# A change to a kernel

A Trainium2 kernel in Tile. Each change is traced through the code before it is run; then its result is given, and at the end why.

## The inputs

The reference program's inputs, by name, type and shape:

~~~text
x: float32 [2, 2048, 512]
ctx_1024: float32 [2, 77, 512]
mask_BxS2_ff1: float32 [2, 77]
g_xattn: float32 [2]
g_ffn: float32 [2]
L0_xattn_Wq: float32 [512, 512]
L0_xattn_bq: float32 [512]
L0_xattn_Wk: float32 [512, 512]
L0_xattn_bk: float32 [512]
L0_xattn_Wv: float32 [512, 512]
L0_xattn_bv: float32 [512]
L0_xattn_Wo: float32 [512, 512]
L0_xattn_bo: float32 [512]
L0_ffn_rhs: float32 [512, 512]
L1_xattn_Wq: float32 [1024, 512]
L1_xattn_Wk: float32 [1024, 512]
L1_xattn_Wv: float32 [1024, 512]
L1_xattn_Wo: float32 [512, 1024]
L1_xattn_bo: float32 [512]
L1_ffn_prototypes: float32 [32, 512]
L1_ffn_B: float32 [32, 16, 512]
L1_ffn_A: float32 [32, 512, 16]
L1_ffn_bias: float32 [32, 512]
L1_ffn_temp: float32 []
~~~

## The kernel

This version passes the check below. Parts that the changes do not touch are left out, as marked.

~~~python
import math
from contextlib import ExitStack
import numpy as np
import concourse.bacc as bacc
import concourse.bass as bass
import concourse.tile as tile
from concourse import bass_isa, bass_utils, mybir
from concourse._compat import with_exitstack
F16 = mybir.dt.float16
F32 = mybir.dt.float32
I32 = mybir.dt.int32
AF = mybir.ActivationFunctionType
ALU = mybir.AluOpType
AX = mybir.AxisListType
PSUM = bass.MemoryType.PSUM
DRAM = bass.MemoryType.DRAM
P = 128
D = 512
NB = 2
T = 2048
S = 77
H = 16
FL = H * S
NBLK = 10
FLP = NBLK * P
LO = FLP - P
MID = LO + FLP - FL
NT = NB * T // P
TPB = T // P
NE = 32
EPS = 1e-5
MAGIC = 12582912.0
LN15 = 15.0 * math.log(2.0)
BIG = 32768.0
G1 = [(0, 6), (6, 12), (12, 16)]
def blk_heads(b):
    lo = b * P
    hi = min(lo + P, FL) - 1
    return lo // S, hi // S + 1
def blk_rows(b):
    return min(P, FL - b * P)
class Clock:
    HOP = 0.0
    slack, infl = 0.0, 1.0
    SAME = {"PE": 0.0, "DVE": 0.127, "ACT": 0.143, "POOL": 0.096, "DMA": 0.0}
    OTHER = {"PE": 0.2, "DVE": 0.15, "ACT": 0.15, "POOL": 0.09, "DMA": 0.0}
    def __init__(self):
        self.free = {e: [[0.0, 1e9]] for e in ("PE", "DVE", "ACT", "POOL", "PORT")}
        self.acc, self.end, self.prog, self.warm, self.floor, self.dmas = {}, 0.0, [], 3.4, 0.0, []
        self.ops, self.last, self.log = [], [], []
    @staticmethod
    def span(ap):
        d = list(ap.ap)
        size = 2 if ap.dtype == F16 else 4
        off, p0, p1 = ap.offset, 0, 1
        if ap.space != DRAM:
            row, n = d.pop(0)
            p0, off = divmod(off, row)
            p1 = p0 + n
        return ap.tensor.name, off * size, (off + sum((n - 1) * s for s, n in d) + 1) * size, p0, p1
    def busy(self, t):
        return max([a[4] for q in self.acc.get(t.tensor.name, ()) for a in q], default=0.0)
    def when(self, ap):
        n, lo, hi, p0, p1 = self.span(ap)
        return max([a[4] for q in self.acc.get(n, ()) for a in q if lo < a[1] and hi > a[0]], default=0.0)
# ... lines 66 to 79 left out
    def spans(self, me, reads, writes):
        rd, wr = [self.span(v) for v in reads], [self.span(v) for v in writes]
        return rd, [(wr[0][0], 0, 2048, 0, P)] if me == "PE" else wr
    def probe(self, stages, reads, writes):
        eng, cost, port = stages[0]
        t = self.ready(eng, *self.spans(eng, reads, writes))
        return self.fit(self.free, eng, t, cost, port)[1] + cost
# ... lines 87 to 100 left out
    def seek(gaps, t, cost):
        i = len(gaps) - 1
        while i and gaps[i - 1][1] >= t + cost:
            i -= 1
        while max(gaps[i][0], t) + cost > gaps[i][1]:
            i += 1
        return i, max(gaps[i][0], t)
    def fit(self, free, me, t, cost, port):
        while True:
            i, f = self.seek(free[me], t, cost)
            if not port:
                return [(me, i)], f
            j, g = self.seek(free["PORT"], f, cost)
            if g <= f:
                return [(me, i), ("PORT", j)], f
            t = g
    @staticmethod
    def take(gaps, i, first, cost):
        s, e = gaps[i]
        gaps[i : i + 1] = [g for g in ([s, first], [first + cost, e]) if g[1] - g[0] > 0.03]
# ... lines 121 to 167 left out
    def refine(self, rounds):
# ... lines 169 to 171 left out
        for i, (_, deps) in enumerate(self.ops):
# ... lines 173 to 177 left out
        for _ in range(rounds):
# ... lines 179 to 184 left out
        return best
    def add(self, fn, stages, reads, writes, order, alts=None):
        alts = [([(e, c * (1.0 if e == "PE" else self.infl), g) for e, c, g in s], late, f)
                for s, late, f in alts or [(stages, 0.0, fn)]]
# ... lines 189 to 195 left out
        else:
# ... lines 197 to 205 left out
            for g, k in at:
                self.take(self.free[g], k, first, cost)
                if len(self.free[g]) > 80:
                    del self.free[g][0]
            t = first + cost
        i = len(self.prog)
        for sp, w in [(s, False) for s in rd] + [(s, True) for s in wr]:
            q = self.acc.setdefault(sp[0], ([], []))
            if w:
                for k in range(2):
                    q[k][:] = [a for a in q[k] if not (sp[1] <= a[0] and a[1] <= sp[2] and sp[3] <= a[2] and a[3] <= sp[4])]
            q[0 if w else 1].append((*sp[1:], t, me, i))
        self.ops.append((alts, deps))
        self.last.append(t)
        self.end = max(self.end, t)
        self.prog.append((first, len(self.prog), fn, order, stages[0][:2]))
def _cols(ap):
    n = 1
    for s in ap.shape[1:]:
        n *= s
    return n
class Engine:
    def __init__(self, e, name, clock):
        self.e, self.name, self.clock = e, name, clock
    def __getattr__(self, op):
        f = getattr(self.e, op)
        def call(*a, **k):
            outs, ins = self.parts(a, k)
            self.clock.add(lambda: f(*a, **k), self.stages(op, outs, ins, ALU.pow in a), ins, outs, self.name)
        return call
    @staticmethod
    def parts(a, k):
        aps = [v for v in a if hasattr(v, "tensor")]
        kws = {n: v for n, v in k.items() if hasattr(v, "tensor")}
        outs = [kws.pop(n) for n in ("out", "accum_out") if n in kws]
        if "out" not in k and aps:
            outs.insert(0, aps.pop(0))
        return outs, aps + list(kws.values())
    def stages(self, op, outs, ins, power=False):
        o = outs[0]
        n = _cols(o)
        if "dma" in op:
            tr = "transpose" in op
            b = n * o.shape[0] * (2 if o.dtype == F16 else 4)
            return [("HWDGE", 0.62 if tr else 0.45, 0.65),
                    ("DMA", 0.875e-3 * n if tr else b / 360e3, 0.95 + self.clock.slack)]
        nm = self.name
        if nm == "PE":
            return [(nm, max((4 if ins[0].dtype == F32 else 1) * n * 0.4167e-3 + 0.0037, 0.027), 0.0)]
        ni = max([n] + [_cols(v) for v in ins])
        ptr = sum(1 for v in ins[1:] if _cols(v) == 1)
        ps = any(v.space == PSUM for v in ins)
        if nm == "ACT":
            return [(nm, 0.095 + ni * 0.833e-3 + 0.093 * (ptr + (len(outs) > 1)) - 0.045 * ps, 0.0)]
        inner = [v for v in ins if v.space != PSUM and _cols(v) > 1]
        if nm == "DVE":
            c, two = 1.04e-3, o.space != PSUM and not ps and n > 1
            fast = op in ("tensor_copy", "tensor_scalar")
            if fast and two:
                c = 0.52e-3
            if op == "memset":
                c = 0.52e-3 if o.dtype == F16 else 1.04e-3
            if op == "reciprocal":
                c = 6.25e-3
            port = (fast and two) or (op in ("tensor_tensor", "scalar_tensor_tensor") and len(inner) > 1)
            return [(nm, 0.08 + ni * c + 0.06 * ptr + 0.05 * ps, float(port))]
        if op == "partition_all_reduce":
            return [(nm, 0.6 + ni * 6.3e-3, 1.0)]
        bc = any(s == 0 for v in ins for s, _ in list(v.ap)[1:])
        c = (1.66e-3 if bc else 1.9e-3 if o.dtype == F16 else 2.08e-3) if op == "tensor_tensor" else (0.39e-3 if o.dtype == F16 else 0.86e-3) if op == "memset" else 0.9e-3
        b = 0.46 + 0.17 * n if power else 0.26
        return [(nm, b + ni * c, float(op != "memset"))]
def first_of(choices, *a):
    alts = []
    for e, op, late in choices:
        outs, ins = e.parts(a, {})
        st = e.stages(op, outs, ins)
        alts.append((st, late, lambda f=getattr(e.e, op): f(*a)))
    c = e.clock
    best = min(range(len(alts)), key=lambda i: c.probe(alts[i][0], ins, outs) + alts[i][1] * alts[i][0][0][1])
    st, late, fn = alts.pop(best)
    alts.insert(0, (st, late, fn))
    c.add(fn, st, ins, outs, choices[best][0].name, alts)
@with_exitstack
def flamingo(ctx: ExitStack, tc: tile.TileContext, I, out):
    nc = tc.nc
    opt = dict(first=(11, 10, 4, 4, 3),carve=('uuuu', 'utt'),bufs=(11, 12, 4, 5, 4, 2),pol=(9, 0, 0.2, 0, -0.5),pr=(10, 0, 5, 5, 0, 0, 0, 0),keep=5,bias=(1,0.6,1),win=-1,bonus=(0, 0, 0, -2),load='wk0 wv0 wk1_0 wq0 wk1_1 wo0 rhs wv1_1 wq1_1 wq1_0 wv1_0 wo1_0 wo1_1 At Bt',l1=1,res=(0, 1),ref=2,lat=(.05,.1,1),whole=(6,1,1,0,0))
    opt.update(I.get("_opt", {}))
    ck = Clock()
    ck.HOP, ck.slack, ck.infl = opt.get("lat", (0.18, 0.0, 1.0))
    V, SC, G, PE, SY = (Engine(e, n, ck) for e, n in (
        (nc.vector, "DVE"), (nc.scalar, "ACT"), (nc.gpsimd, "POOL"), (nc.tensor, "PE"), (nc.sync, "SP")))
    bias_ = opt.get("bias", (0.0, 0.0, 0.0))
    def tt(*a):
        first_of(((V, "tensor_tensor", bias_[0]), (G, "tensor_tensor", 0.0)), *a)
    def cpy(*a):
        first_of(((V, "tensor_copy", bias_[1]), (SC, "copy", 0.0)), *a)
    def zero(t):
        first_of(((V, "memset", bias_[2]), (G, "memset", 0.0)), t, 0.0)
    cp = ctx.enter_context(tc.tile_pool(name="cp", bufs=1))
    pp = ctx.enter_context(tc.tile_pool(name="pp", bufs=1))
    dr = ctx.enter_context(tc.tile_pool(name="dr", bufs=1, space=DRAM))
    psp = ctx.enter_context(tc.tile_pool(name="psp", bufs=1, space=PSUM))
    banks = [psp.tile([P, 512], F32, tag=f"bank{i}", name=f"bank{i}") for i in range(8)]
    dvb = banks.pop()
    def ct(name, shape, dt=F32):
        return cp.tile(shape, dt, tag=name, name=name)
    def mm(but=None):
        t = min((b for b in banks if b is not but), key=ck.busy)
        banks.remove(t)
        banks.append(t)
        return t
    slots = {}
    def slot_pool(tag, shape, dt, n):
        slots[tag] = {"free": [], "shape": shape, "dt": dt, "left": n, "n": 0}
    def acq(tag, keep=0):
        r = slots[tag]
        while r["left"] + len(r["free"]) <= keep:
            yield False
        if r["left"]:
            r["left"] -= 1
            r["n"] += 1
            t = cp.tile(r["shape"], r["dt"], tag=f"{tag}_{r['n']}", name=f"{tag}_{r['n']}")
            if tag == "pp":
                V.memset(t[:, FL:], 0.0)
            return t
        t = min(r["free"], key=ck.when)
        r["free"] = [q for q in r["free"] if q is not t]
        return t
    def rel(tag, t):
        slots[tag]["free"].append(t)
    def carve(t, tags):
        flat = t.rearrange("p a n -> p (a n)")
        o = 0
        for g in tags:
            g = {"u": "u", "E": "E", "p": "pp", "t": "pt"}[g]
            n = {"u": D, "E": FL, "pp": FLP // 2, "pt": FLP // 2}[g]
            v = flat[:, o : o + n]
            o += n
            if g == "pp":
                v = f16v(v)
                V.memset(v[:, FL:], 0.0)
            elif g == "pt":
                v = f16v(v).rearrange("p (a n) -> p a n", n=P)
            rel(g, v)
    def until(*names):
        while not all(sw.get(n) for n in names):
            yield False
    def f16v(t):
        return t.bitcast(F16)
    nx, nu, ne, npp, npt, nw = opt.get("bufs", (10, 17, 4, 4, 6, 4))
    n1 = opt.get("first", (10, 8, 4, 2, 2))
    for tag, shape, dt, n in (("x", [P, D], F32, n1[0]), ("u", [P, D], F32, n1[1]), ("E", [P, FL], F32, n1[2]),
                              ("pp", [P, FLP], F16, n1[3]), ("pt", [P, NBLK, P], F16, n1[4]),
                              ("W", [P, 4, D], F32, nw)):
        slot_pool(tag, shape, dt, n)
    def split(h, l, src, scale):
        SC.activation(h, src, AF.Copy, scale=scale)
        V.scalar_tensor_tensor(l, src, scale, h, ALU.mult, ALU.subtract)
    sw = {"l1": 0}
    done = {"x": 0, "L0": 0, "L1": 0}
    mhalf = ct("mhalf", [P, 2])
    V.memset(mhalf, -0.5)
    phalf = ct("phalf", [P, 2])
    V.memset(phalf, 0.5)
    magic = ct("magic", [P, 1])
    V.memset(magic, MAGIC)
    unmagic = ct("unmagic", [P, 1])
    V.memset(unmagic, -MAGIC)
    mx = ct("mx", [P, 18 + P])
    V.memset(mx, 0.0)
    ipad = pp.tile([P, 320], F16, tag="ipad", name="ipad")
    V.memset(ipad, 0.0)
    G.affine_select(out=ipad[:, 96:224], in_=ipad[:, 96:224], compare_op=ALU.not_equal, fill=1.0,
                    base=0, pattern=[[-1, P]], channel_multiplier=1)
    eye = pp.tile([P, P], F32, tag="eye", name="eye")
    V.tensor_copy(eye, ipad[:, 96:224])
    ctxT = pp.tile([P, 4, NB, S], F32, tag="ctxT", name="ctxT")
    SY.dma_start(out=ctxT, in_=I["ctxT"].rearrange("(k p) b s -> p k b s", p=P))
    cols = ct("cols", [P, 16])
    SY.dma_start(out=cols, in_=I["cols"])
    bq, bk, bv, bo1 = (cols[:, i : i + 4] for i in range(0, 16, 4))
    row = pp.tile([P, D + NB * S + 5], F32, tag="row", name="row")
    mk = row[:, D : D + NB * S].rearrange("p (b s) -> p b s", b=NB)
    gv = row[:, D + NB * S : D + NB * S + 4]
    tmpb = row[:, D + NB * S + 4 :]
    def absmax(c0, src):
        n = len(src.shape) - 1
        V.tensor_reduce(mx[: src.shape[0], c0 : c0 + 1], src, (AX.X, AX.XY, AX.XYZ)[n - 1],
                        ALU.max, apply_absolute_value=True)
    def norm2(c0, src, junk=None):
        n = _cols(src)
        j = None
        if junk is None:
            j = yield from acq("E")
            junk = f16v(j)
        jv = junk[: src.shape[0], :n]
        if len(src.shape) == 3:
            jv = jv.rearrange("p (a b) -> p a b", a=src.shape[1])
        c = mx[: src.shape[0], c0 : c0 + 1]
        SC.activation(jv, src, AF.Square, accum_out=c)
        G.tensor_tensor(c, c, phalf[: src.shape[0], :1], ALU.pow)
        if j is not None:
            rel("E", j)
        yield True
    def gmax(name, c0, c1):
        k = c1 - c0
        am = ct(name, [P, k])
        cb = ct(name + "_r", [8, P])
        ps = mm()
        PE.transpose(ps[:, :P], mx[:, c0 : c0 + P], eye)
        V.tensor_reduce(cb[:k, :1], ps[:k, :P], AX.X, ALU.max)
        V.tensor_copy(cb[:k, 1:], cb[:k, :1].broadcast_to([k, P - 1]))
        ps = mm()
        PE.transpose(ps[:, :k], cb[:k, :], eye[:k, :k])
        V.tensor_scalar(am, ps[:, :k], 1e-15, None, ALU.max)
        return am
    def pow2_of(name, am):
        k = am.shape[-1]
        e = ct(name + "_e", [P, k])
        V.tensor_scalar(e.bitcast(I32), am.bitcast(I32), 0x7F800000, None, ALU.bitwise_and)
        s = ct(name + "_s", [P, k])
        V.reciprocal(s, e)
        V.tensor_scalar(s, s, 8192.0, None, ALU.mult)
        return s
    def bound(name, am, add=None):
        t = ct(name, [P, 1])
        V.tensor_tensor(t, am[:, 1:2], am[:, 2:3], ALU.max)
        V.tensor_scalar(t, t, am[:, 0:1], 64.0, ALU.mult, ALU.mult)
        if add is not None:
            V.tensor_tensor(t, t, add, ALU.add)
        V.tensor_scalar(t, t, 1e-15, None, ALU.max)
        return pow2_of(name + "2", t)
    W = {}
    A = ct("A", [P, 4, 2, FL], F16)
    U = ct("U", [P, NBLK, 2, D], F16)
    BB = ct("BB", [P, 4, 2, D], F16)
    AA = ct("AA", [P, 4, 2, D], F16)
    Bh, Bl, Ah, Al = BB[:, :, 0], BB[:, :, 1], AA[:, :, 0], AA[:, :, 1]
    def w32(t):
        return t.bitcast(F32).rearrange("p (k n) -> p k n", k=4)
# ... lines 447 to 451 left out
    def loader():
        src = {"wk0": I["wk0T"], "wq0": I["wq0T"], "wv0": I["wv0T"], "wo0": I["wo0T"], "rhs": I["rhs"],
               "wk1_0": I["wk1T"][:, :512], "wk1_1": I["wk1T"][:, 512:],
               "wq1_0": I["wq1"][:512, :], "wq1_1": I["wq1"][512:, :],
               "wv1_0": I["wv1T"][:, :512], "wv1_1": I["wv1T"][:, 512:],
               "wo1_0": I["wo1T"][:512, :], "wo1_1": I["wo1T"][512:, :],
               "Bt": I["Bt"], "At": I["At"]}
        names = opt.get("load", "wk0 wq0 wv0 wo0 rhs wk1_0 wk1_1 wq1_0 wq1_1 wv1_0 wv1_1 wo1_0 wo1_1 Bt At").split()
        for i, n in enumerate(names):
            if all(q in ("wo1_0", "wo1_1", "Bt", "At") for q in names[i:]):
# ... lines 462 to 464 left out
            def at(k):
                q = slots[k]
                return 0.0 if q["left"] else min([ck.when(t) for t in q["free"]], default=1e9)
# ... lines 468 to 480 left out
    def early_over():
        while not sw.get("late") or len(slots["Wu"]["free"]) < 2:
            yield False
    def wget(n):
        while n not in W:
            yield False
        return W[n]
    def wrel(n):
        rel(wtag[n], W.pop(n))
    def proj(wt, evac):
        for m2 in range(2):
            ps = mm()
            for m in range(2):
                mo = 2 * m2 + m
                o = ps[:, m * NB * S : (m + 1) * NB * S]
                for k in range(4):
                    PE.matmul(o, wt[:, k, mo * P : (mo + 1) * P], ctxT[:, k].rearrange("p b s -> p (b s)"),
                              start=(k == 0), stop=(k == 3))
            evac(m2, ps)
            yield True
    def evac_bias(dst, bias):
        def f(m2, ps):
            for m in range(2):
                mo = 2 * m2 + m
                SC.activation(dst[:, mo, :], ps[:, m * NB * S : (m + 1) * NB * S], AF.Identity,
                              bias=bias[:, mo : mo + 1])
        return f
# ... lines 508 to 514 left out
    c0 = ct("c0", [P, 1])
    c1 = ct("c1", [P, 1])
    kf = pp.tile([P, 4, NB * S], F32, tag="kf", name="kf")
    vf = pp.tile([P, 4, NB * S], F32, tag="vf", name="vf")
    kst1_d = dr.tile([P, H, S], F16, tag="kst_d", name="kst_d")
    kb_d = dr.tile([2, H, S], F16, tag="kb_d", name="kb_d")
    v01_d = dr.tile([P, 2 * NBLK * 96], F16, tag="v0_d", name="v0_d")
    v0f1_d = dr.tile([P, D], F16, tag="v0f_d", name="v0f_d")
    A1_d = dr.tile([P, 8, FL], F16, tag="A_d", name="A_d")
    U1_d = dr.tile([4, 2, P, FLP], F16, tag="U_d", name="U_d")
    S_ = {}
# ... lines 526 to 533 left out
        hl = f16v(t)[:, : 8 * S].rearrange("p (a g s) -> p a g s", a=2, g=4)
# ... lines 535 to 543 left out
        ps2 = mm(), mm()
        bl = f16v(t)[:4, 8 * S + FL : 16 * S + FL].rearrange("p (a g s) -> p a g s", a=2, g=4)
        for g2, ps in enumerate(ps2):
# ... lines 547 to 560 left out
    def prepK():
        w = yield from wget("wk0")
        yield from proj(w, evac_bias(kf, bk))
        wrel("wk0")
        absmax(0, kf)
        yield True
        S_["K"] = pow2_of("sK", gmax("amK", 0, 1))
        yield from until("row")
        V.tensor_scalar(sKb, anyv, S_["K"], None, ALU.mult)
        sw["kf"] = True
        yield from build_k(0, kst)
        sw["k"] = True
# ... lines 573 to 612 left out
        for hl in range(2):
# ... lines 614 to 622 left out
                    V.scalar_tensor_tensor(vbd[r, :, c], src, S_["V"][r, :], vbd[r, :, c],
                                           ALU.mult, ALU.subtract)
# ... lines 625 to 642 left out
        h0, h1 = blk_heads(0)
# ... lines 644 to 680 left out
    def prepR():
# ... lines 682 to 684 left out
        yield True
        ps = mm()
        for k in range(4):
            PE.transpose(ps[:, k * P : (k + 1) * P], rmx[:, k * P : (k + 1) * P], eye)
        sc = ct("rsc", [P, 2, 4])
        V.tensor_reduce(sc[:, 0], ps.rearrange("p (k n) -> p k n", k=4), AX.X, ALU.max)
        V.tensor_scalar(sc[:, 0], sc[:, 0], 1e-12, 1.0 / 127.0, ALU.max, ALU.mult)
        V.reciprocal(sc[:, 1], sc[:, 0])
        yield True
        for i, dst in enumerate((rsb, rmx)):
            w = yield from acq("u")
            cpy(w.rearrange("p (k n) -> p k n", k=4), sc[:, i].unsqueeze(2).broadcast_to([P, 4, P]))
            ps = mm()
            for k in range(4):
                PE.transpose(ps[:, k * P : (k + 1) * P], w[:, k * P : (k + 1) * P], eye)
            cpy(dst, ps)
            rel("u", w)
            yield True
        for k in range(4):
            tt(rhs[:, k], rhs[:, k], rmx, ALU.mult)
            SC.activation(rhs[:, k], rhs[:, k], AF.Identity, bias=magic)
            V.tensor_scalar(rhs[:, k], rhs[:, k], MAGIC, -127.0, ALU.subtract, ALU.max)
            V.tensor_scalar(rq[:, k], rhs[:, k], 127.0, None, ALU.min)
            yield True
        wrel("rhs")
        rel("u", rmx)
        sw["R"] = True
    c3 = ct("c3", [P, 1])
    c4 = ct("c4", [P, 1])
    def heads_of(kt):
        return kt.rearrange("p (m r s) -> p m r s", m=8, r=2)
    def compact(name):
        return pp.tile([P, 8, S], F32, tag=name, name=name)
    def pairs():
        kt = yield from acq("E")
        zero(kt)
        return kt
    def evac_heads(kt, kc, i):
        def f(m2, ps):
            p4 = ps[:, : 4 * S].rearrange("p (m b s) -> p m b s", m=2, b=2)
            mo = 4 * i + 2 * m2
            for r in range(2):
                rs = slice(64 * r, 64 * r + 64)
                cpy(heads_of(kt)[rs, mo : mo + 2, r, :], p4[rs, :, 0, :])
            cpy(kc[:, mo : mo + 2, :], p4[:, :, 1, :])
        return f
    def norm_heads(c0, c1, kt, kc, junk=None):
        yield from norm2(c0, kt, junk)
        yield from norm2(c1, kc, junk)
        V.tensor_tensor(mx[:, c0 : c0 + 1], mx[:, c0 : c0 + 1], mx[:, c1 : c1 + 1], ALU.max)
    def fold(ps, wof, m, kt, h0, h1):
        for pr in range(h0 // 2, h1 // 2):
            PE.matmul(ps[:, (2 * pr - h0) * S : (2 * pr - h0 + 2) * S], wof(pr)[:, m * P : (m + 1) * P],
                      kt[:, 2 * pr * S : 2 * (pr + 1) * S], start=True, stop=True)
    def prepA():
        yield from wget("wk1_0")
        kt = yield from pairs()
        kc = compact("k1")
        for i in range(2):
            w = yield from wget(f"wk1_{i}")
            yield from proj(w, evac_heads(kt, kc, i))
            wrel(f"wk1_{i}")
        yield from norm_heads(4, 7, kt, kc, A[:, 0].rearrange("p a n -> p (a n)"))
        yield True
        wq1 = []
        for i in range(2):
            w = yield from wget(f"wq1_{i}")
            yield from norm2(5 + i, w, A[:, 1 + i].rearrange("p a n -> p (a n)"))
            wq1.append(w)
            yield True
        sA = bound("sA", gmax("am2", 4, 7))
        S_["A"], S_["k1"] = sA, kc
        V.reciprocal(c3, sA)
        V.tensor_scalar(c3, c3, 2.0 ** -14, None, ALU.mult)
        yield True
        for h0, h1 in G1:
            for ki in range(4):
                ps = mm()
                fold(ps, lambda pr: wq1[pr // 4][:, pr % 4, :], ki, kt, h0, h1)
                split(A[:, ki, 0, h0 * S : h1 * S], A[:, ki, 1, h0 * S : h1 * S], ps[:, : (h1 - h0) * S], sA)
                yield True
        rel("E", kt)
        wrel("wq1_0")
        wrel("wq1_1")
        sw["A"] = True
    def prepU():
        yield from wget("wv1_0")
        kt = yield from pairs()
        kc = compact("v1")
        for i in range(2):
            w = yield from wget(f"wv1_{i}")
            yield from proj(w, evac_heads(kt, kc, i))
            wrel(f"wv1_{i}")
        yield from norm_heads(8, 16, kt, kc)
        absmax(11, bo1)
        yield True
        wo1 = []
        for i in range(2):
            w = yield from wget(f"wo1_{i}")
            yield from norm2(9 + i, w)
            wo1.append(w)
            yield True
        am3 = gmax("am3", 8, 12)
        sU = bound("sU", am3, am3[:, 3:4])
        S_["U"], S_["v1"] = sU, kc
        V.reciprocal(c4, sU)
        V.tensor_scalar(c4, c4, tg[:, 1:2], 2.0 ** -15, ALU.mult, ALU.mult)
        yield True
        yield from early_over()
        for m in range(4):
            hl = []
            for a in range(2):
                t = yield from acq("pp", 1 - a)
                hl.append(t)
            for h0, h1 in G1:
                ps = mm()
                fold(ps, lambda pr: wo1[pr // 4][:, pr % 4, :], m, kt, h0, h1)
                if h0 == 0:
                    V.tensor_scalar(ps[:, :S], ps[:, :S], bo1[:, m : m + 1], None, ALU.add)
                cs = slice(h0 * S, h1 * S)
                split(hl[0][:, cs], hl[1][:, cs], ps[:, : (h1 - h0) * S], sU)
                yield True
            cpy(hl[0][:, FL:], hl[0][:, LO:MID])
            cpy(hl[1][:, FL : 2 * FL - MID], hl[0][:, MID:FL])
            for a in range(2):
                SY.dma_start_transpose(U[:, :, a, m * P : (m + 1) * P], hl[a])
                rel("pp", hl[a])
            yield True
        rel("E", kt)
        wrel("wo1_0")
        wrel("wo1_1")
        sw["U"] = True
    def prep1b():
        kt = yield from pairs()
        for src, kc, sc, bias in ((I["wq1"], S_["k1"], S_["A"], None), (I["wo1T"], S_["v1"], S_["U"], bo1)):
            for r in range(2):
                rs = slice(64 * r, 64 * r + 64)
                cpy(heads_of(kt)[rs, :, r, :], kc[rs])
            yield True
            for pr in range(8):
                w = yield from acq("u")
                SY.dma_start(out=w, in_=src[pr * P : (pr + 1) * P, :])
                yield True
                c2 = slice(2 * pr * S, 2 * (pr + 1) * S)
                st = yield from acq("pp")
                sv = st[:, :FL].rearrange("p (m a n) -> p m a n", m=4, a=2)
                for m2 in range(2):
                    ps = mm()
                    for j in range(2):
                        m = 2 * m2 + j
                        o = ps[:, 2 * j * S : 2 * (j + 1) * S]
                        PE.matmul(o, w[:, m * P : (m + 1) * P], kt[:, c2], start=True, stop=True)
                        if bias is not None and pr == 0:
                            V.tensor_scalar(o[:, :S], o[:, :S], bias[:, m : m + 1], None, ALU.add)
                    ms = slice(2 * m2, 2 * m2 + 2)
                    split(sv[:, ms, 0, :], sv[:, ms, 1, :],
                          ps[:, : 4 * S].rearrange("p (k n) -> p k n", k=2), sc)
                    yield True
                rel("u", w)
                d = A1_d[:, :, c2] if bias is None else U1_d[:, :, :, c2].rearrange("m a p n -> p (m a) n")
                SY.dma_start(out=d, in_=sv.rearrange("p m a n -> p (m a) n"))
                if bias is not None and pr == 7:
                    c = FL - 2 * S
                    for a, t0, s0, s1 in ((0, FL, LO, MID), (1, FL, MID, FL), (1, 2 * FL - MID, MID, MID + FLP + MID - 2 * FL)):
                        SY.dma_start(out=U1_d[:, a, :, t0 : t0 + s1 - s0].rearrange("m p n -> p m n"),
                                     in_=sv[:, :, 0, s0 - c : s1 - c])
                rel("pp", st)
                yield True
        rel("E", kt)
        sw["1b"] = True
    mph = ct("mph", [P, 4, NE], F16)
    mpl = ct("mpl", [P, 4, NE], F16)
    bst = ct("bst", [96, D], F16)
    np2 = ct("np2", [P, NE])
    c5 = ct("c5", [P, 1])
    c6 = ct("c6", [P, 1])
    c7 = ct("c7", [P, 1])
    rt = ct("rt", [P, 1])
    wts = []
    def prepM():
        ms = yield from acq("u")
        mp = ms[:, : 4 * NE].rearrange("p (k n) -> p k n", k=4)
        SY.dma_start(out=mp, in_=I["protoT"].rearrange("(k p) n -> p k n", p=P))
        bu = yield from acq("u")
# ... lines 869 to 871 left out
        ones = pp.tile([P, P], F32, tag="ones", name="ones")
# ... lines 873 to 883 left out
        V.reciprocal(rt, rt)
        Bw = yield from wget("Bt")
        yield from norm2(12, Bw)
        yield True
        Aw = yield from wget("At")
        yield from norm2(13, Aw)
        yield True
        absmax(14, mp)
        yield from norm2(15, bs)
        s4 = pow2_of("s4", gmax("am4", 12, 16))
        V.reciprocal(c7, s4[:, 0:1])
# ... lines 895 to 898 left out
        for w, h, l, c in ((Bw, Bh, Bl, 0), (Aw, Ah, Al, 1)):
            for k in range(4):
                t = yield from acq("u")
                G.tensor_tensor(t, w[:, k], s4[:, c : c + 1].broadcast_to([P, D]), ALU.mult)
                cpy(h[:, k], t)
                tt(l[:, k], t, h[:, k], ALU.subtract)
                rel("u", t)
                yield True
        split(mph, mpl, mp, s4[:, 2:3])
        SC.activation(bst, bs, AF.Copy, scale=s4[:96, 3:4])
        V.scalar_tensor_tensor(bst[64:96, :], bs[64:96, :], s4[64:96, 3:4], bst[64:96, :],
                               ALU.mult, ALU.subtract)
        V.tensor_tensor(mp, mp, mp, ALU.mult)
        ps = mm()
        for k in range(4):
            PE.matmul(ps[:, :NE], ones, mp[:, k, :], start=(k == 0), stop=(k == 3))
        V.tensor_scalar(np2, ps[:, :NE], -1.0, None, ALU.mult)
        V.reciprocal(c5, s4[:, 2:3])
        V.tensor_scalar(c5, c5, 2.0 ** -10, None, ALU.mult)
        V.tensor_tensor(c6, s4[:, 0:1], s4[:, 1:2], ALU.mult)
        V.reciprocal(c6, c6)
        V.tensor_scalar(c6, c6, tg[:, 3:4], 512.0, ALU.mult, ALU.mult)
        yield True
        rel("u", ms)
        rel("u", bu)
        sw["M"] = True
    x_t, small, ph = {}, {}, {}
    def sml(c, lo, hi):
        n = x_t[c].tensor.name
        if n not in small:
            small[n] = cp.tile([P, 168], F32, tag=f"s_{n}", name=f"s_{n}")
        return small[n][:, lo:hi]
    where_ = {}
    def pst(c, lo, hi):
        n = x_t[c].tensor.name
        i = where_.setdefault(n, len(where_))
        assert i < 12
        return dvb[:, 17 * i + lo : 17 * i + hi]
    def ln(c):
        xt = x_t[c]
        xn = yield from acq("u", 3 if sw.get("1b") else opt.get("keep", 4))
        st = sml(c, 0, 6)
        V.bn_stats(st, xt)
        mv = sml(c, 6, 8)
        V.bn_aggr(mv, st)
        rr = sml(c, 8, 9)
        G.tensor_scalar(rr, mv[:, 1:2], EPS, 2.0 ** -22, ALU.add, ALU.mult)
        G.tensor_tensor(rr, rr, mhalf[:, :1], ALU.pow)
        yield True
        m = pst(c, 16, 17)
        V.tensor_scalar(m, mv[:, 0:1], rr, -1.0, ALU.mult, ALU.mult)
        V.scalar_tensor_tensor(xn, xt, rr, m.broadcast_to([P, D]), ALU.mult, ALU.add)
        yield True
        return xn
    def hl_T(xn):
        hl = yield from acq("u")
        h = f16v(hl)
        SC.copy(h[:, :D], xn)
        tt(h[:, D : 2 * D], xn, h[:, :D], ALU.subtract)
# ... lines 958 to 961 left out
        SY.dma_start_transpose(v, h)
        rel("u", hl)
        yield True
        return xT, v
    def probs_T(E, pack):
        ph = yield from acq("pp", 1 if sw.get("U") else opt.get("res", (0, 1))[1])
        SC.copy(ph[:, :FL], E)
        if pack:
# ... lines 970 to 987 left out
        return PTh, PTl
    def softmax(E3, o, h0, h1, raw, nm, su, scale, shift):
        o3 = o.rearrange("p (h s) -> p h s", s=S)
        V.tensor_reduce(raw[:, h0:h1], o3, AX.X, ALU.max, negate=True)
        V.tensor_scalar(nm[:, h0:h1], raw[:, h0:h1], scale, shift, ALU.mult, ALU.add)
        for h in range(h0, h1):
            SC.activation(E3[:, h, :], o3[:, h - h0, :], AF.Exp, bias=nm[:, h : h + 1],
                          scale=scale, accum_out=su[:, h : h + 1])
    def mm12(ps, xv, wh, wl, stop=True):
        n = 0
        for x0, w_ in ((0, wh), (0, wl), (4, wh)):
            for k in range(4):
                PE.matmul(ps, xv[:, x0 + k, :], w_(k), start=(n == 0), stop=stop and n == 11)
                n += 1
    def L0(c):
# ... lines 1003 to 1011 left out
        ps = mm()
# ... lines 1013 to 1039 left out
        E = yield from acq("E", 0 if sw.get("U") else opt.get("res", (0, 0))[0])
        E3 = E.rearrange("p (h s) -> p h s", s=S)
        raw, nm, su = pst(c, 0, 16), sml(c, 32, 48), sml(c, 48, 64)
        for h0, h1 in G1:
# ... lines 1044 to 1056 left out
        ps = mm()
# ... lines 1058 to 1077 left out
        ps = mm()
# ... lines 1079 to 1086 left out
        V.tensor_reduce(am, xn, AX.X, ALU.max, apply_absolute_value=True)
# ... lines 1088 to 1091 left out
        SC.activation(xn, xn, AF.Identity, bias=magic, scale=iv)
        yield True
        hl = yield from acq("u")
        h = f16v(hl)[:, :D]
        SC.activation(h, xn, AF.Identity, bias=unmagic)
# ... lines 1097 to 1104 left out
        ps = mm()
# ... lines 1106 to 1112 left out
    def L1(c):
# ... lines 1114 to 1130 left out
        E = yield from acq("E", 0 if sw.get("U") else opt.get("res", (0, 0))[0])
        E3 = E.rearrange("p (h s) -> p h s", s=S)
        raw, nm, su = pst(c, 0, 16), sml(c, 32, 48), sml(c, 48, 64)
        for h0, h1 in G1:
# ... lines 1135 to 1147 left out
        PTh, PTl = yield from probs_T(E, True)
        ps = mm()
        banks.pop()
        for i, (p_, u_) in enumerate(((PTh, 0), (PTh, 1), (PTl, 0))):
            for k in range(NBLK - 1):
                PE.matmul(ps, p_[:, k, :], U[:, k, u_, :], start=(i + k == 0), stop=False)
# ... lines 1154 to 1159 left out
        done["L1"] += 1
        V.scalar_tensor_tensor(xt, ps, c4, xt, ALU.mult, ALU.add)
        banks.append(ps)
        yield True
    def M1(c):
        xt = x_t[c]
        xn = yield from ln(c)
        xq = sml(c, 11, 12)
        rr, var = sml(c, 8, 9), sml(c, 7, 8)
        V.tensor_scalar(xq, rr, rr, 2.0 ** -13, ALU.mult, ALU.mult)
        V.tensor_scalar(xq, xq, var, None, ALU.mult)
        xT, xv = yield from hl_T(xn)
        yield from until("M")
        while not wts:
            yield False
        wt, top, wT, pw = wts.pop(0)
        ps = mm()
        o = ps[:, :NE]
        mm12(o, xv, lambda k: mph[:, k, :], lambda k: mpl[:, k, :])
        n0, nd, wp = pw[:, :NE], pw[:, NE : 2 * NE], pw[:, 2 * NE :]
        V.scalar_tensor_tensor(n0, o, c5, np2, ALU.mult, ALU.add)
        V.tensor_scalar(nd, n0, xq, 0.0, ALU.subtract, ALU.min)
        m8 = sml(c, 16, 24)
        V.max(m8, nd)
        V.max(wp[:, :8], nd)
        dd = sml(c, 12, 14)
        G.tensor_scalar(dd, m8[:, 0:2], -1.0, None, ALU.mult)
        G.tensor_tensor(dd, dd, phalf, ALU.pow)
        V.tensor_copy(top[:, 0:2], wp[:, 0:2])
        t = sml(c, 96, 128)
        V.match_replace(t, top, nd, 1.0)
        yield True
        e = sml(c, 14, 15)
        V.tensor_scalar(e, dd[:, 0:1], dd[:, 1:2], None, ALU.subtract)
        SC.activation(e, e, AF.Exp, scale=rt)
        r = sml(c, 15, 16)
        V.tensor_scalar(r, e, 1.0, None, ALU.add)
        V.reciprocal(r, r)
        V.tensor_scalar(e, e, r, None, ALU.mult)
        w = sml(c, 128, 160)
        V.tensor_scalar(n0, nd, m8[:, 0:1], r, ALU.is_equal, ALU.mult)
        V.tensor_scalar(wp, n0, e, None, ALU.max)
        V.scalar_tensor_tensor(w, t, 0.0, wp, ALU.is_gt, ALU.mult)
        yield True
        hw = yield from acq("u")
        ps = mm()
        mm12(ps, xv, lambda k: Bh[:, k, :], lambda k: Bl[:, k, :])
        rel("u", xT)
        SC.activation(wt[:, 0:NE], w, AF.Copy, scale=2.0 ** 14)
        V.scalar_tensor_tensor(wt[:, NE : 2 * NE], w, 2.0 ** 14, wt[:, 0:NE], ALU.mult, ALU.subtract)
        SC.copy(wt[:, 2 * NE : 3 * NE], wt[:, 0:NE])
        SY.dma_start_transpose(wT, wt)
# ... lines 1212 to 1215 left out
        hT, hv = yield from hl_T(hw)
        ps = mm()
        mm12(ps, hv, lambda k: Ah[:, k, :], lambda k: Al[:, k, :], stop=False)
        PE.matmul(ps, wT[:96, :], bst, start=False, stop=True)
        rel("u", hT)
        wts.append((wt, top, wT, pw))
        V.scalar_tensor_tensor(xt, ps, c6, xt, ALU.mult, ALU.add)
        b, r = divmod(c, TPB)
        SY.dma_start(out=out[b, r * P : (r + 1) * P, :], in_=xt)
        rel("x", x_t.pop(c))
        yield True
    def chain(c):
        while done["x"] != c:
            yield False
        xt = yield from acq("x")
        done["x"] += 1
        b, r = divmod(c, TPB)
        SY.dma_start(out=xt, in_=I["x"][b, r * P : (r + 1) * P, :])
        x_t[c] = xt
        yield True
        for i, f in enumerate((L0, F0, L1, M1)):
            ph[c] = i
            yield from f(c)
    def grow(dst):
        for i, t_ in enumerate(("x", "u", "E", "pp", "pt")):
            slots[t_]["left"] += dst[i] - size[i]
            size[i] = dst[i]
    def more():
        yield from until("loaded")
        cv = opt.get("carve", ("uuuu", "uuuu", "ppt", "ttt"))
        for i in range(nw):
            t = yield from acq("W")
            carve(t, cv[i])
        yield from until("M", "A", "U")
        grow(opt.get("mid", size))
        yield from until("1b")
        carve(S_["k1"], opt.get("c1", "u"))
        carve(S_["v1"], opt.get("c2", "u"))
        grow((nx, nu, ne, npp, npt))
    def second():
        yield from until("M")
        yield from prep0b()
        yield from prep1b()
    size = list(n1)
    def where(g):
        o = []
        while g is not None:
            o.append(f"{g.__name__}:{g.gi_frame.f_lineno}")
            g = g.gi_yieldfrom
        return o
    nch = opt.get("nch") or NT
    stg, late, age, urge, end = opt.get("pol", (9.0, 0.0, 0.5, 0.0, 0.0))
    pr = opt.get("pr", (0,) * 9)
    jobs = [[0.0, -urge - u_, g, 0] for u_, g in zip((0,) + tuple(pr), (
        loader(), prepK(), prepQ(), prepB(), prepV(), prepR(), prepA(), prepU(), prepM()))]
    jobs += [[0.0, -99.0, more(), 0], [0.0, late, second(), 0]]
    jobs += [[stg * c, c, chain(c), 0] for c in range(nch)]
    bonus = opt.get("bonus", (0.0, 0.0, 0.0, 0.0))
    blocked, now, marks, fin = [], 0.0, {}, {}
    steps, win = {}, opt.get("win", 1.0)
    def step(j):
        return (j[2].__name__, j[3])
    def est(j):
        t = j[0] + (j[1] if j[2].__name__ != "chain" else 0.0)
        eng, cost = steps.get(step(j), ("", 0.0))
        for s, e in ck.free.get(eng, ()):
            if max(s, t) + cost <= e:
                return max(s, t)
        return t
    def key(j):
        if j[2].__name__ != "chain":
            return j[0] + j[1]
        return j[0] - bonus[ph.get(j[1], 0)] + (age if len(jobs) + len(blocked) > nx else end) * j[1]
    tab = opt.get("tab")
    span_ = {}
    def ident(j):
        return (j[2].__name__, j[1] if j[2].__name__ == "chain" else 0, j[3])
    def pick():
        if tab:
            return min((tab.get(ident(j), j[0]), i) for i, j in enumerate(jobs))[1]
        if win < 0:
            return min((key(j), i) for i, j in enumerate(jobs))[1]
        es = [(est(j), j) for j in jobs]
        t0 = min(e for e, _ in es)
        def prio(e, j):
            if j[2].__name__ != "chain":
                return (-1000.0, e)
            a_ = age if len(jobs) + len(blocked) > nx else end
            return (a_ * j[1] - bonus[ph.get(j[1], 0)], e)
# ... lines 1305 to 1359 left out
    for t, _, fn in sorted(prog, key=lambda q: q[:2]):
# ... lines 1361 to 1363 left out
def build(shapes, nch=None, opt=None):
    nc = bacc.Bacc("TRN2", target_bir_lowering=False, num_devices=1)
    I = {n: nc.dram_tensor(n + "_dram", list(s), F32, kind="ExternalInput").ap() for n, s in shapes.items()}
    I["_opt"] = dict(opt or {}, nch=nch)
    out = nc.dram_tensor("out_0_dram", [NB, T, D], F32, kind="ExternalOutput").ap()
    with tile.TileContext(nc, auto_bufs=True, schedule_with_timeline_sim=True) as tc:
        flamingo(tc, I, out)
    nc.finalize()
    return nc
# ... lines 1373 to 1396 left out
def kernel(**inputs):
    a = lay(inputs)
    nc = build({k: v.shape for k, v in a.items()})
    r = bass_utils.run_bass_kernel_spmd(nc, [{k + "_dram": v for k, v in a.items()}], core_ids=[0])
    return r.results[0]["out_0_dram"]
~~~

## The check

Each version is built for the chip and then run in the instruction-level simulator with its race detector on. The run must end, and the outputs must be finite and agree with the reference within bounds. A version can fail by a data race, a semaphore race, a deadlock, NaN or inf, wrong values, a read of memory that it has not written, or a refusal by the build. The simulator fills memory that was never written with NaN and refuses most reads of bytes that still belong to an earlier tile. Tile gives a tile its slot at its first write; tiles of one tag take their slots in the order in which the code first writes them, while other ready work may be reordered; a deadlock over slots is found when the kernel is built.

## Change 1, to the kernel above

~~~diff
--- before.py
+++ after.py
@@ -251,7 +251,8 @@
                     ("DMA", 0.875e-3 * n if tr else b / 360e3, 0.95 + self.clock.slack)]
         nm = self.name
         if nm == "PE":
-            return [(nm, max((4 if ins[0].dtype == F32 else 1) * n * 0.4167e-3 + 0.0037, 0.027), 0.0)]
+            half = ins[0].dtype == F32 and ins[1].shape[0] == 64
+            return [(nm, max((2 if half else 4 if ins[0].dtype == F32 else 1) * n * 0.4167e-3 + 0.0037, 0.027), 0.0)]
         ni = max([n] + [_cols(v) for v in ins])
         ptr = sum(1 for v in ins[1:] if _cols(v) == 1)
         ps = any(v.space == PSUM for v in ins)
@@ -289,7 +290,7 @@
 @with_exitstack
 def flamingo(ctx: ExitStack, tc: tile.TileContext, I, out):
     nc = tc.nc
-    opt = dict(first=(11, 10, 4, 4, 3),carve=('uuuu', 'utt'),bufs=(11, 12, 4, 5, 4, 2),pol=(9, 0, 0.2, 0, -0.5),pr=(10, 0, 5, 5, 0, 0, 0, 0),keep=5,bias=(1,0.6,1),win=-1,bonus=(0, 0, 0, -2),load='wk0 wv0 wk1_0 wq0 wk1_1 wo0 rhs wv1_1 wq1_1 wq1_0 wv1_0 wo1_0 wo1_1 At Bt',l1=1,res=(0, 1),ref=2,lat=(.05,.1,1),whole=(6,1,1,0,0))
+    opt = dict(first=(11, 10, 3, 4, 3),carve=('uuuu', 'utt'),bufs=(11, 11, 4, 5, 4, 2),pol=(9, 0, 0.2, 0, -0.5),pr=(10, 0, 5, 5, 0, 0, 0, 0),keep=5,bias=(1,0.6,1),win=-1,bonus=(0, 0, 0, -2),load='wk0 wv0 wk1_0 wq0 wk1_1 wo0 rhs wv1_1 wq1_1 wq1_0 wv1_0 wo1_0 wo1_1 At Bt',l1=1,res=(0, 1),ref=2,lat=(.05,.1,1),whole=(6,1,1,0,0))
     opt.update(I.get("_opt", {}))
     ck = Clock()
     ck.HOP, ck.slack, ck.infl = opt.get("lat", (0.18, 0.0, 1.0))
@@ -373,6 +374,7 @@
     unmagic = ct("unmagic", [P, 1])
     V.memset(unmagic, -MAGIC)
     mx = ct("mx", [P, 18 + P])
+    cb = ct("cb", [8, P])
     V.memset(mx, 0.0)
     ipad = pp.tile([P, 320], F16, tag="ipad", name="ipad")
     V.memset(ipad, 0.0)
@@ -411,7 +413,6 @@
     def gmax(name, c0, c1):
         k = c1 - c0
         am = ct(name, [P, k])
-        cb = ct(name + "_r", [8, P])
         ps = mm()
         PE.transpose(ps[:, :P], mx[:, c0 : c0 + P], eye)
         V.tensor_reduce(cb[:k, :1], ps[:k, :P], AX.X, ALU.max)
@@ -711,40 +712,35 @@
         sw["R"] = True
     c3 = ct("c3", [P, 1])
     c4 = ct("c4", [P, 1])
-    def heads_of(kt):
-        return kt.rearrange("p (m r s) -> p m r s", m=8, r=2)
     def compact(name):
-        return pp.tile([P, 8, S], F32, tag=name, name=name)
-    def pairs():
-        kt = yield from acq("E")
-        zero(kt)
-        return kt
-    def evac_heads(kt, kc, i):
+        return pp.tile([P, NB, 8, S], F32, tag=name, name=name)
+    def evac_heads(kc, i):
         def f(m2, ps):
-            p4 = ps[:, : 4 * S].rearrange("p (m b s) -> p m b s", m=2, b=2)
             mo = 4 * i + 2 * m2
-            for r in range(2):
-                rs = slice(64 * r, 64 * r + 64)
-                cpy(heads_of(kt)[rs, mo : mo + 2, r, :], p4[rs, :, 0, :])
-            cpy(kc[:, mo : mo + 2, :], p4[:, :, 1, :])
+            cpy(kc[:, :, mo : mo + 2, :], ps[:, : 4 * S].rearrange("p (m b s) -> p b m s", m=2, b=2))
         return f
-    def norm_heads(c0, c1, kt, kc, junk=None):
-        yield from norm2(c0, kt, junk)
-        yield from norm2(c1, kc, junk)
-        V.tensor_tensor(mx[:, c0 : c0 + 1], mx[:, c0 : c0 + 1], mx[:, c1 : c1 + 1], ALU.max)
-    def fold(ps, wof, m, kt, h0, h1):
-        for pr in range(h0 // 2, h1 // 2):
-            PE.matmul(ps[:, (2 * pr - h0) * S : (2 * pr - h0 + 2) * S], wof(pr)[:, m * P : (m + 1) * P],
-                      kt[:, 2 * pr * S : 2 * (pr + 1) * S], start=True, stop=True)
+    def fold(wof, kc, b, prs, ms):
+        a = mm()
+        ps2 = a, mm(a)
+        o = 0
+        for m in ms:
+            for pr in prs:
+                for r in range(2):
+                    rs = slice(64 * r, 64 * r + 64)
+                    PE.matmul(ps2[r][:, o : o + S], wof(pr)[rs, m * P : (m + 1) * P], kc[rs, b, pr, :],
+                              start=True, stop=True)
+                o += S
+        return [ps[:, :o] for ps in ps2]
+    def head2(t, pr0, n, r):
+        return t[:, 2 * pr0 * S : 2 * (pr0 + n) * S].rearrange("p (m r s) -> p m r s", m=n, r=2)[:, :, r, :]
     def prepA():
         yield from wget("wk1_0")
-        kt = yield from pairs()
         kc = compact("k1")
         for i in range(2):
             w = yield from wget(f"wk1_{i}")
-            yield from proj(w, evac_heads(kt, kc, i))
+            yield from proj(w, evac_heads(kc, i))
             wrel(f"wk1_{i}")
-        yield from norm_heads(4, 7, kt, kc, A[:, 0].rearrange("p a n -> p (a n)"))
+        yield from norm2(4, kc.rearrange("p b m s -> p (b m s)"), A[:, 0].rearrange("p a n -> p (a n)"))
         yield True
         wq1 = []
         for i in range(2):
@@ -757,25 +753,24 @@
         V.reciprocal(c3, sA)
         V.tensor_scalar(c3, c3, 2.0 ** -14, None, ALU.mult)
         yield True
-        for h0, h1 in G1:
+        for i in range(2):
             for ki in range(4):
-                ps = mm()
-                fold(ps, lambda pr: wq1[pr // 4][:, pr % 4, :], ki, kt, h0, h1)
-                split(A[:, ki, 0, h0 * S : h1 * S], A[:, ki, 1, h0 * S : h1 * S], ps[:, : (h1 - h0) * S], sA)
+                ps2 = fold(lambda pr: wq1[pr // 4][:, pr % 4, :], kc, 0, range(4 * i, 4 * i + 4), (ki,))
+                for r, ps in enumerate(ps2):
+                    split(head2(A[:, ki, 0], 4 * i, 4, r), head2(A[:, ki, 1], 4 * i, 4, r),
+                          ps.rearrange("p (m s) -> p m s", s=S), sA)
                 yield True
-        rel("E", kt)
         wrel("wq1_0")
         wrel("wq1_1")
         sw["A"] = True
     def prepU():
         yield from wget("wv1_0")
-        kt = yield from pairs()
         kc = compact("v1")
         for i in range(2):
             w = yield from wget(f"wv1_{i}")
-            yield from proj(w, evac_heads(kt, kc, i))
+            yield from proj(w, evac_heads(kc, i))
             wrel(f"wv1_{i}")
-        yield from norm_heads(8, 16, kt, kc)
+        yield from norm2(8, kc.rearrange("p b m s -> p (b m s)"))
         absmax(11, bo1)
         yield True
         wo1 = []
@@ -796,13 +791,13 @@
             for a in range(2):
                 t = yield from acq("pp", 1 - a)
                 hl.append(t)
-            for h0, h1 in G1:
-                ps = mm()
-                fold(ps, lambda pr: wo1[pr // 4][:, pr % 4, :], m, kt, h0, h1)
-                if h0 == 0:
-                    V.tensor_scalar(ps[:, :S], ps[:, :S], bo1[:, m : m + 1], None, ALU.add)
-                cs = slice(h0 * S, h1 * S)
-                split(hl[0][:, cs], hl[1][:, cs], ps[:, : (h1 - h0) * S], sU)
+            for i in range(2):
+                ps2 = fold(lambda pr: wo1[pr // 4][:, pr % 4, :], kc, 0, range(4 * i, 4 * i + 4), (m,))
+                if i == 0:
+                    V.tensor_scalar(ps2[0][:, :S], ps2[0][:, :S], bo1[:, m : m + 1], None, ALU.add)
+                for r, ps in enumerate(ps2):
+                    split(head2(hl[0], 4 * i, 4, r), head2(hl[1], 4 * i, 4, r),
+                          ps.rearrange("p (m s) -> p m s", s=S), sU)
                 yield True
             cpy(hl[0][:, FL:], hl[0][:, LO:MID])
             cpy(hl[1][:, FL : 2 * FL - MID], hl[0][:, MID:FL])
@@ -810,17 +805,11 @@
                 SY.dma_start_transpose(U[:, :, a, m * P : (m + 1) * P], hl[a])
                 rel("pp", hl[a])
             yield True
-        rel("E", kt)
         wrel("wo1_0")
         wrel("wo1_1")
         sw["U"] = True
     def prep1b():
-        kt = yield from pairs()
         for src, kc, sc, bias in ((I["wq1"], S_["k1"], S_["A"], None), (I["wo1T"], S_["v1"], S_["U"], bo1)):
-            for r in range(2):
-                rs = slice(64 * r, 64 * r + 64)
-                cpy(heads_of(kt)[rs, :, r, :], kc[rs])
-            yield True
             for pr in range(8):
                 w = yield from acq("u")
                 SY.dma_start(out=w, in_=src[pr * P : (pr + 1) * P, :])
@@ -828,17 +817,14 @@
                 c2 = slice(2 * pr * S, 2 * (pr + 1) * S)
                 st = yield from acq("pp")
                 sv = st[:, :FL].rearrange("p (m a n) -> p m a n", m=4, a=2)
-                for m2 in range(2):
-                    ps = mm()
-                    for j in range(2):
-                        m = 2 * m2 + j
-                        o = ps[:, 2 * j * S : 2 * (j + 1) * S]
-                        PE.matmul(o, w[:, m * P : (m + 1) * P], kt[:, c2], start=True, stop=True)
-                        if bias is not None and pr == 0:
-                            V.tensor_scalar(o[:, :S], o[:, :S], bias[:, m : m + 1], None, ALU.add)
-                    ms = slice(2 * m2, 2 * m2 + 2)
-                    split(sv[:, ms, 0, :], sv[:, ms, 1, :],
-                          ps[:, : 4 * S].rearrange("p (k n) -> p k n", k=2), sc)
+                ps2 = fold(lambda _: w, kc, 1, (pr,), range(4))
+                if bias is not None and pr == 0:
+                    for m in range(4):
+                        o = ps2[0][:, m * S : (m + 1) * S]
+                        V.tensor_scalar(o, o, bias[:, m : m + 1], None, ALU.add)
+                for r, ps in enumerate(ps2):
+                    rs = slice(r * S, (r + 1) * S)
+                    split(sv[:, :, 0, rs], sv[:, :, 1, rs], ps.rearrange("p (m s) -> p m s", s=S), sc)
                     yield True
                 rel("u", w)
                 d = A1_d[:, :, c2] if bias is None else U1_d[:, :, :, c2].rearrange("m a p n -> p (m a) n")
@@ -850,7 +836,6 @@
                                      in_=sv[:, :, 0, s0 - c : s1 - c])
                 rel("pp", st)
                 yield True
-        rel("E", kt)
         sw["1b"] = True
     mph = ct("mph", [P, 4, NE], F16)
     mpl = ct("mpl", [P, 4, NE], F16)
@@ -926,7 +911,7 @@
     def sml(c, lo, hi):
         n = x_t[c].tensor.name
         if n not in small:
-            small[n] = cp.tile([P, 168], F32, tag=f"s_{n}", name=f"s_{n}")
+            small[n] = cp.tile([P, 128], F32, tag=f"s_{n}", name=f"s_{n}")
         return small[n][:, lo:hi]
     where_ = {}
     def pst(c, lo, hi):
@@ -1186,7 +1171,7 @@
         G.tensor_scalar(dd, m8[:, 0:2], -1.0, None, ALU.mult)
         G.tensor_tensor(dd, dd, phalf, ALU.pow)
         V.tensor_copy(top[:, 0:2], wp[:, 0:2])
-        t = sml(c, 96, 128)
+        t = sml(c, 64, 96)
         V.match_replace(t, top, nd, 1.0)
         yield True
         e = sml(c, 14, 15)
@@ -1196,7 +1181,7 @@
         V.tensor_scalar(r, e, 1.0, None, ALU.add)
         V.reciprocal(r, r)
         V.tensor_scalar(e, e, r, None, ALU.mult)
-        w = sml(c, 128, 160)
+        w = sml(c, 96, 128)
         V.tensor_scalar(n0, nd, m8[:, 0:1], r, ALU.is_equal, ALU.mult)
         V.tensor_scalar(wp, n0, e, None, ALU.max)
         V.scalar_tensor_tensor(w, t, 0.0, wp, ALU.is_gt, ALU.mult)
@@ -1247,10 +1232,12 @@
             t = yield from acq("W")
             carve(t, cv[i])
         yield from until("M", "A", "U")
+        carve(S_["k1"][:, 0], opt.get("c1", "u"))
+        carve(S_["v1"][:, 0], opt.get("c2", "u"))
         grow(opt.get("mid", size))
         yield from until("1b")
-        carve(S_["k1"], opt.get("c1", "u"))
-        carve(S_["v1"], opt.get("c2", "u"))
+        carve(S_["k1"][:, 1], opt.get("c1", "u"))
+        carve(S_["v1"][:, 1], opt.get("c2", "u"))
         grow((nx, nu, ne, npp, npt))
     def second():
         yield from until("M")
~~~

### Trace

1. The diff in order.
 - `stages`: modelled PE cost for a 64-partition fp32 moving operand.
 - `opt`: first E 4→3, final u 12→11.
 - `cb`: one shared [8, P] tile replaces one `name + "_r"` tile per `gmax`.
 - `compact`: [P, 8, S] becomes [P, NB, 8, S]; `pairs`, `heads_of` and `norm_heads` go.
 - `evac_heads`: one copy for both batches.
 - `fold`: K=64 matmuls, halves r=0/1, into two banks; `head2` is new.
 - `prepA`, `prepU`, `prep1b`: use `kc` directly, without an E tile.
 - `sml`: 168→128 columns; `t` moves to 64:96 and `w` to 96:128.
 - `more`: carves half 0 of k1/v1 after M, A, U, and half 1 after 1b.

2. Cost hunk. `ins[1].shape[0] == 64` needs two PE inputs. Matmul passes lhsT and rhs, transpose passes input and identity, so both have them. Modelled times move.

3. Space. k1 and v1 grow from 8·77·4 = 2464 to 4928 bytes each, +4928 together. One u tile less is −2048. Eleven `s_` tiles lose 40·4 = 160 each, −1760. The printed gmax calls are amK, am2, am3 and am4, so one cb for at least four saves 1536 or more. The sum is −5344 against +4928. E still ends at 4, through `grow`. Usage does not rise.

4. Shared `cb`. Is it read before it is written, or overwritten too early? `V.tensor_reduce(cb[:k, :1], ...)` and the broadcast copy fill rows 0..k-1 before `PE.transpose(ps[:, :k], cb[:k, :], ...)` reads just those rows. `gmax` has no yield, and Tile orders the next call's write behind that read.

5. Evacuation. `proj` puts m at column m·154 and b at 77 inside it; `"p (m b s) -> p b m s"` gives [P, 2, 2, 77], the same shape as `kc[:, :, mo : mo + 2, :]`. For i=0, m2=0 mo is 0; for i=1, m2=1 mo is 6, covering 6..7. All 8 pairs of both batches are written before any read. `cpy` uses VectorE or ScalarE, both of which may read PSUM.

6. Norms. `kc.rearrange("p b m s -> p (b m s)")` is [P, 1232]. The junk view holds 2464 fp16 in `A[:, 0]` or an E tile, so it fits. The joint norm is at least the old maximum, and at most √2 larger, so the bound stays a bound. `gmax("am2", 4, 7)` reads columns 4, 5, 6 and `gmax("am3", 8, 12)` reads 8..11, each written; columns 7 and 16 are no longer needed.

7. `fold` head mapping. Pair pr, half r: `wof(pr)[rs, ...]` holds rows 128·pr+64r.., and `kc[rs, b, pr, :]` holds head 2pr+r at the same partitions. Removing the zeros of `kt` removes only zero products. prepA writes 4·77 = 308 columns per bank. `head2(A[:, ki, 0], 4, 4, 1)` starts at column 616 and takes the odd heads, [P, 4, 77], matching the source. Two passes of i cover heads 0..15.

8. Row tiles. Can rows 0–63 and 64–127 write one bank at once? The Trainium skill's PSUM page says different row tiles may not. `ps2 = a, mm(a)` with `b is not but` gives r=0 and r=1 separate banks. In prepA and prepU both banks are evacuated before the yield, so a later row tile in that bank waits on the read. Several `start=True` matmuls in one bank clear only bits, and each column group is a single matmul, so nothing accumulates.

9. Bias. In prepU i=0, `ps2[0][:, :S]` is pr=0, r=0, head 0, as before. In prep1b o advances once per m, so `ps2[0][:, m * S : (m + 1) * S]` is head 0 for block m. `sv[:, :, 0, rs]` is [P, 4, 77], matching.

10. Yield in prep1b. `split(...)` for r=0 is followed by `yield True` inside the r loop. Can another job take `ps2[1]` before its split is recorded? Nothing removes that bank from `banks`, unlike L1, which does `banks.pop()`. `mm` picks `min(..., key=ck.busy)`; `ps2[1]` then counts as busy until the fold's last matmul. A job that runs in the gap takes it only if every other bank in the list has a later busy time. `fold` just took the two least busy, so the other five are older in pick order but may carry later booked evacuations. If it were taken, split r=1 would be ordered after the newcomer's write and read foreign finite sums. There are 16 such gaps (2 sources × 8 pairs). The step loop that sets j[0] is left out, so whether it happens is not decided by printed lines. `second` has late=0 and chains carry 0.2·c, so `second` tends to be resumed early. The exposure stays open as a possibility.

11. Carves. `S_["k1"][:, 0]` is [P, 8, S], and flat it is 616, of which u takes 512. Half 0 is last read by fold in prepA/prepU, before `sw["A"]`/`sw["U"]`; prep1b reads only `kc[rs, 1, ...]`. Half 1 is carved after `sw["1b"]`. Its offset is 2464 bytes = 77·32, so it keeps the 32-byte alignment the Trainium skill's DMA page asks of a transpose.

12. Slots. Does E=3 starve? prepA, prepU and prep1b no longer hold an E; before, up to two of four were held. `norm2` takes one and returns it without a yield in between. u starts at 10 as before and gains k1/v1 halves earlier, so no new waiting cycle appears.

13. `sml`. Printed uses end at 64 (`su`), then 64:96 and 96:128. `t` and `w` are written by `match_replace` and the last `scalar_tensor_tensor` before use, in M1, after L1's statistics are dead. No printed slice passes 128; slices in left-out lines are not decided.

14. Weighing. Mapping, bounds, space, alignment and lifetimes close. The riskiest new access is the split of `ps2[1]` after the yield in prep1b; `min(..., key=ck.busy)` makes its reuse in a short gap unlikely but does not exclude it. If it fails, finite wrong values come first. A pass is forecast, with modest confidence.

Verdict before the run: it passes the check (chance of passing: 58 in 100).

### Result

The version produced NaN or inf.

~~~text
NonfiniteError: pp_3_183 has 37400 nonfinite elements, 94.86607142857143%
~~~

## Trying a fix

Step 10 found the likely fault. `pp_3_183` is an `st` slot; 37400 at 94.866% means 39424 = 128·4·77 elements, one `sv[:, :, a, rs]` half. Foreign sums from `ps2[1]`, multiplied by `sc`, overflow fp16 to inf. Both splits must precede the yield.

~~~diff
--- before.py
+++ after.py
@@ -826,5 +826,5 @@
                     rs = slice(r * S, (r + 1) * S)
                     split(sv[:, :, 0, rs], sv[:, :, 1, rs], ps.rearrange("p (m s) -> p m s", s=S), sc)
-                    yield True
+                yield True
                 rel("u", w)
                 d = A1_d[:, :, c2] if bias is None else U1_d[:, :, :, c2].rearrange("m a p n -> p (m a) n")
~~~

With the yield after the r loop, no other job can call `mm` between `fold` and the second split, so both banks are read before a newcomer writes them. No tile, byte or bank is added. One yield fewer per pair changes the job order and the timeline. The remaining risk is a second fault in left-out lines, such as an `sml` slice past column 128 or a bank held across a yield. Chance of passing: 84 in 100.

The patched version passed the check.

The pass confirms that the `yield True` between the two splits of `prep1b` was the fault; `prepU`, whose views have the same shape, was left as it was. The tile name and the count alone do not tell `st` from an `hl` tile of `prepU`; the patch does. It does not name the job that wrote the bank, and that the foreign sums overflowed is inferred from the message, since no value of them is printed. The patch cures the fault and gives up one point per pair at which other jobs could be recorded between the splits. The K=64 folds stay. The patched version was not run on a chip.

## Why change 1 failed

The rule comes from the code: `mm()` reserves nothing. A bank it returns is safe only while its matmuls and its evacuation are recorded in one step without a `yield`, or while it is off `banks`, as in `L1`. Tile keeps the order in which the code issues the accesses, so it protects whatever sums were written last, not the ones the split was meant to read.

Before the change, `prep1b` took one `ps` per `m2` and split it before yielding.

The trace in hindsight. Step 10 reached the place and the order of events and left the exposure open. Step 14 then called the reuse unlikely because of `min(..., key=ck.busy)`. That was assumed, not checked: the other banks may carry later evacuations, as step 10 itself says, while `ps2[1]` has none booked, so it can be the least busy. That `prep1b` yields with an unevacuated bank still in `banks` was visible before the run, 16 times over.

Step 14 also said that "finite wrong values" would come first, after step 10 wrote of "foreign finite sums". Sums that are finite in PSUM need not stay finite after the split: it writes `sv`, an fp16 view, with scale `sc`, and `pow2_of` fits that scale only to the bounded intended sums, so overflow to inf could not be ruled out.

To carry over. When a generator fills one or more PSUM banks from a shared least-busy list, check that no `yield` falls between the filling of a bank and the end of its evacuation unless that bank is taken off the list. Then carry any foreign data through the scale and output dtype.
